# A change to a kernel

A Trainium2 kernel in raw Bass. Each change is traced through the code before it is run; then its result is given, and at the end why.

## The inputs

From the reference program:

~~~python
kernel_name = 'mk_macaron_d1_jaxref_r8_e040f0'
~~~

The reference program's inputs, by name, type and shape:

~~~text
L0_attn_batch: float32 [32, 256, 128]
L0_attn_W_qkv: float32 [128, 384]
L0_attn_u_qkv: float32 [384]
L0_attn_sigma_qkv: float32 [1]
L0_attn_W_proj: float32 [128, 128]
L0_attn_u_proj: float32 [128]
L0_attn_sigma_proj: float32 [1]
L0_ffn_waff: float32 [8, 128]
L0_ffn_W1: float32 [8, 128, 512]
L0_ffn_b1: float32 [8, 512]
L0_ffn_W2: float32 [8, 512, 128]
L0_ffn_b2: float32 [8, 128]
L0_ffn_affinity_threshold: float32 []
~~~

## The kernel

This version passes the check below. Parts that the changes do not touch are left out, as marked.

~~~python
import numpy as np
import concourse.bass as bass
from concourse import mybir
from contextlib import ExitStack
F32 = mybir.dt.float32
BF16 = mybir.dt.bfloat16
I32 = mybir.dt.int32
ALU = mybir.AluOpType
ACT = mybir.ActivationFunctionType
AX = mybir.AxisListType
P = 128
D = 128
E, F = 8, 512
FC = F // P
B, S = 32, 256
TPB = S // P
T = B * S
NT = T // P
# ... lines 19 to 23 left out
XW = D + 4
RANK, TOKEN = D + 2, D + 3
STRIDE = 66 * P
H, HD = 16, 8
HP = H // 2
NQ = 4
# ... lines 30 to 35 left out
class Mem:
# ... lines 37 to 48 left out
    def sb(self, name, shape, dt=F32):
        return self.ctx.enter_context(self.nc.sbuf_tensor(name, shape, dt))
    def ps(self, name, shape, dt=F32):
        size = int(np.prod(shape[1:]))
# ... lines 53 to 55 left out
    def sem(self, name):
        sem = self.ctx.enter_context(self.nc.semaphore(name))
# ... lines 58 to 285 left out
def token_stats(nc, m, io, c, x_dram):
    ctx = ExitStack()
    with ctx:
# ... lines 289 to 302 left out
        pad, bn_done, mv_done, var_done, rstd, xnorm_done, xn_done, tr, tr_out, num, num_out = (
# ... lines 304 to 307 left out
        def wait(eng, s, n):
            if n > 0:
                eng.wait_ge(s, n)
# ... lines 311 to 337 left out
        def _(act):
            act.wait_ge(pad, NX + 2)
            def numbers(b, k):
                act.wait_ge(num, b + 1)
                nc.scalar.activation(c.num[:, ds(b * TS, TS), :], p_n[k % 2][:, :, :], ACT.Copy).then_inc(num_out, 1)
            def step(b, k, first, last):
# ... lines 344 to 346 left out
                nc.scalar.activation(xn_t[k % 2][:, :], p_t[k % 2][:, :], ACT.Copy).then_inc(tr_out, 1)
# ... lines 348 to 355 left out
        def _(dve):
# ... lines 357 to 368 left out
            def norm(b, k):
                dve.wait_ge(rstd, b + 1)
                wait(dve, tr, (b - 1) * TS)
                for j in range(TS):
                    v.scalar_tensor_tensor(xn[k % 2][:, j, :], x_row[k][:, j, 0:D], x_row[k][:, j, D:D + 1],
                                           x_row[k][:, j, D + 1:D + 2].to_broadcast([P, D]), ALU.subtract, ALU.mult).then_inc(xn_done, 1)
# ... lines 375 to 382 left out
        def _(pe):
            def project(b, k):
                q = k % 2
                pe.wait_ge(tr_out, b + 1)
                wait(pe, num_out, b - 1)
# ... lines 388 to 406 left out
    c.identb, c.onesb, c.tri = (m.sb(n, [P, P], BF16) for n in ("identb", "onesb", "tri"))
    c.tie = m.sb("tie", [P, TPB, S])
    c.mask = m.sb("mask", [P, 4, P], BF16)
    c.iota, c.part, c.tile1, c.down = m.sb("iota", [P, P]), m.sb("part", [P, 1]), m.sb("tile1", [P, NT]), m.sb("down", [P, E])
# ... lines 411 to 413 left out
    c.waff_t, c.wnorm, c.thr = m.sb("waff_t", [P, E]), m.sb("wnorm", [P, E]), m.sb("thr", [P, 1])
# ... lines 415 to 428 left out
    c.hots = [m.sb(f"hots{k}", [P, 3 * TPB + 1, E], BF16) for k in range(2)]
# ... lines 430 to 433 left out
def route(nc, m, c, tag):
    ctx = ExitStack()
    with ctx:
        t = Mem(nc, ctx)
        def sb(name, shape, dt=F32):
            return t.sb(f"{tag}_{name}", shape, dt)
# ... lines 440 to 444 left out
        W = 32
        NV = 3
        INV_LAG, AHEAD = 3, 3
        den, aff, hot, weight, rest = (sb(n, [P, NT, E]) for n in ("den", "aff", "hot", "weight", "rest"))
        amax, wmax, rank = sb("amax", [P, NT]), sb("wmax", [P, NT]), sb("rank", [P, NT])
        cell = sb("cell", [P, 8])
        pieces, hots = sb("pieces", [P, TPB, B, W], BF16), sb("hots", [P, TPB, B, W], BF16)
        as_rows = [sb(f"asrows{g}", [P, 4, P], BF16) for g in range(NG)]
        beats = [sb(f"beats{k}", [P, S]) for k in range(2)]
        taken = sb("taken", [P, E, NT], BF16)
        total, before, place = (sb(n, [P, E, NT]) for n in ("total", "before", "place"))
# ... lines 456 to 471 left out
        aff_done, hi_done, rested, mid_done, lo_done, hot_done, hots_done = (
            sem(n) for n in ("aff", "hi", "rested", "mid", "lo", "hot", "hots"))
        tr, tr_out, scored, ranked = (sem(n) for n in ("tr", "tro", "scored", "ranked"))
# ... lines 475 to 482 left out
        def _(pool):
            g = nc.gpsimd
            g.memset(pieces[:, :, :, 3 * E:W], 0.0).then_inc(made, 1)
            g.memset(hots[:, :, :, 3 * E:W], 0.0).then_inc(made, 1)
# ... lines 487 to 496 left out
        def _(act):
            a = nc.scalar
            a.activation(iotab[:, :], c.iota[:, :], ACT.Copy).then_inc(iota_done, 1)
            act.wait_ge(made, 5)
            act.wait_ge(aff_done, 1)
            a.activation(piece(pieces, 0), aff[:, :, :].rearrange(by_batch, j=TPB), ACT.Copy).then_inc(hi_done, 1)
            act.wait_ge(rested, 1)
            a.activation(piece(pieces, 1), rest[:, :, :].rearrange(by_batch, j=TPB), ACT.Copy).then_inc(mid_done, 1)
# ... lines 505 to 507 left out
            for r in range(3):
                a.activation(piece(hots, r), hot[:, :, :].rearrange(by_batch, j=TPB), ACT.Copy).then_inc(hots_done, 1)
            def turned(g):
                act.wait_ge(tr, g + 1)
                a.activation(as_rows[g][:, :, :], ps_t[g % 2].bitcast(BF16)[:, 0:4 * P].rearrange("p (w n) -> p w n", w=4),
                             ACT.Copy).then_inc(tr_out, 1)
# ... lines 514 to 525 left out
        def _(pe):
            te = nc.tensor
            pe.wait_ge(sum_ask, 1)
            te.matmul(ps_sum, c.ones[:, :], cell[:, 0:1], start=True, stop=True).then_inc(sum_got, 1)
            pe.wait_ge(taken_done, 1)
            flat = taken[:, :, :].rearrange("p e t -> p (e t)")
            te.matmul(ps_n.rearrange("p e t -> p (e t)"), c.onesb[:, :], flat, start=True, stop=True).then_inc(counted, 1)
            te.matmul(ps_pre.rearrange("p e t -> p (e t)"), c.tri[:, :], flat, start=True, stop=True).then_inc(counted, 1)
            pe.wait_ge(lo_done, 1)
# ... lines 535 to 555 left out
            for g in range(NG):
# ... lines 557 to 559 left out
                for i in range(BG):
                    b = g * BG + i
                    if b >= NBANK:
                        pe.wait_ge(ranked, (b - NBANK + 1) * TPB)
# ... lines 564 to 573 left out
        def _(dve):
# ... lines 575 to 582 left out
            v.tensor_tensor(aff[:, :, :], c.num[:, :, :], den[:, :, :], ALU.mult).then_inc(aff_done, 1)
            dve.wait_ge(aff_done, 1)
            v.tensor_reduce(cell[:, 0:1], aff[:, :, :], axis=AX.XY, op=ALU.add).then_inc(sum_ask, 1)
# ... lines 586 to 588 left out
            v.tensor_tensor(rest[:, :, :].rearrange(by_batch, j=TPB), aff[:, :, :].rearrange(by_batch, j=TPB), piece(pieces, 0),
                            ALU.subtract).then_inc(rested, 1)
            s.step(v.tensor_tensor(weight[:, :, :], weight[:, :, :], bc(c.down[:, :], full, 1), ALU.mult))
            s.step(v.tensor_reduce(wmax[:, :], weight[:, :, :], axis=AX.X, op=ALU.max))
            v.tensor_tensor(hot[:, :, :], weight[:, :, :], bc(wmax[:, :], full, 2), ALU.is_equal).then_inc(hot_done, 1)
# ... lines 594 to 596 left out
            dve.wait_ge(mid_done, 1)
            v.tensor_tensor(piece(pieces, 2), rest[:, :, :].rearrange(by_batch, j=TPB), piece(pieces, 1), ALU.subtract).then_inc(lo_done, 1)
            dve.wait_ge(sum_got, 1)
            v.scalar_tensor_tensor(cell[:, 1:2], ps_sum, 1.0 / (T * E), c.thr[:, :], ALU.mult, ALU.subtract).then_inc(e_ask, 1)
# ... lines 601 to 619 left out
            def carry(g):
                dve.wait_ge(s_done, g + 1)
                dve.wait_ge(ranked, (g + 1) * TG)
                of = slice(g * TG, (g + 1) * TG)
                v.tensor_tensor(at_t[:, 2, of, :], at_s[:, of, :], bc(rank[:, of], [P, TG, NS], 2), ALU.mult).then_inc(rank_done, 1)
            for g in range(NG):
# ... lines 626 to 628 left out
                for b in range(g * BG, (g + 1) * BG):
                    dve.wait_ge(scored, b + 1)
                    for j in range(TPB):
                        n = b * TPB + j
                        if n >= 2:
                            dve.wait_ge(ranked, n - 1)
                        v.scalar_tensor_tensor(beats[j][:, :], ps_b[b % NBANK][:, j, :], amax[:, n:n + 1], c.tie[:, j, :],
                                               ALU.subtract, ALU.is_gt, accum_out=rank[:, n:n + 1]).then_inc(ranked, 1)
# ... lines 637 to 659 left out
def experts(nc, m, io, c, tag, y_dram, by_slot):
    ctx = ExitStack()
    with ctx:
# ... lines 663 to 681 left out
        xn_done, x_tr, x_tr_out, up, gelu, down, y_done, w1_done, kept = (
            sem(n) for n in ("xn", "xtr", "xtro", "up", "gelu", "down", "y", "w1", "kept"))
        blk = ctx.enter_context(nc.Block())
        rows = io["rows"]
        def wait(eng, s, n):
            if n > 0:
                eng.wait_ge(s, n)
# ... lines 689 to 701 left out
        def _(pool):
            def gather(j):
                s = (j // 2) % NR
                pool.indirect_dma_start(x_row[s][:, j % 2, :], None, rows,
                                        bass.IndirectOffsetOnAxis(ap=c.gidx[:, j:j + 1], axis=0)).then_inc(x_in[s], 16)
# ... lines 707 to 713 left out
            else:
                for j in range(NS):
# ... lines 716 to 718 left out
                    to = x_row[s][:, j % 2, TOKEN:TOKEN + 1].bitcast(I32)
# ... lines 720 to 722 left out
        def _(sp):
# ... lines 724 to 728 left out
            else:
                for j in range(NS):
# ... lines 731 to 735 left out
                    sp.dma_start(x_row[s][:, j % 2, :], io["buckets"][ds(first[j % IDS], P), :]).then_inc(x_in[s], 16)
# ... lines 737 to 739 left out
        def _(act):
            a = nc.scalar
            def turn_x(i):
                act.wait_ge(x_tr, 2 * i + 2)
                wait(act, up, 2 * (i - NX) + 2)
                a.activation(xn_t[i % NX][:, :, :], ps_x[i % 2], ACT.Copy).then_inc(x_tr_out, 1)
            def bend(j, e):
                act.wait_ge(up, j + 1)
                wait(act, down, j - NB + 1)
# ... lines 749 to 761 left out
        def _(pe):
            te = nc.tensor
            def turn_x(i):
                wait(pe, x_tr_out, i - 1)
                for j in (2 * i, 2 * i + 1):
                    pe.wait_ge(xn_done, j + 1)
                    te.transpose(ps_x[i % 2][:, j % 2, :], xn[j % NN][:, :], c.ident[:, :]).then_inc(x_tr, 1)
# ... lines 769 to 776 left out
            def contract(j, e):
# ... lines 778 to 784 left out
                last.then_inc(down, 1)
# ... lines 786 to 797 left out
        def _(dve):
# ... lines 799 to 807 left out
            def norm(j):
# ... lines 809 to 813 left out
                v.tensor_scalar(xn[j % NN][:, :], x[:, j % 2, 0:D], x[:, j % 2, D:D + 1], x[:, j % 2, D + 1:D + 2],
                                ALU.subtract, ALU.mult).then_inc(xn_done, 1)
# ... lines 816 to 818 left out
            def finish(i):
                s = i % NR
                dve.wait_ge(down, 2 * i + 2)
# ... lines 822 to 835 left out
def attention(nc, m, io, c, x_dram):
    ctx = ExitStack()
    with ctx:
        t = Mem(nc, ctx)
        sb = lambda n, s, dt=F32: t.sb(f"at_{n}", s, dt)
        sem = lambda n: t.sem(f"at_{n}")
        two = lambda n, s, dt=F32: [sb(f"{n}{k}", s, dt) for k in range(2)]
# ... lines 843 to 849 left out
        xa, xr, x2 = two("xa", [P, TPB, D + 2]), two("xr", [P, TPB, D]), [sb(f"x2{k}", [P, TPB, XW]) for k in range(NQ)]
# ... lines 851 to 853 left out
        xn2, x2t = two("xn2", [P, TPB, D]), two("x2t", [P, S])
# ... lines 855 to 860 left out
        mp, mt = two("mp", [P, TPB, 3, H], BF16), two("mt", [3 * H, S], BF16)
# ... lines 862 to 865 left out
        mr = t.ps("at_mr", [P, 2 * S])
        mi = [t.ps(f"at_mi{k}", [P, 2 * S]) for k in range(2)]
        qkd = [nc.dram_tensor(f"at_qkd{k}", (6 * P, S), BF16, kind="Internal").ap() for k in range(2)]
        xa_in, xr_in = ([sem(f"{n}{k}") for k in range(2)] for n in ("xa_in", "xr_in"))
        row_out = [sem(f"row_out{k}") for k in range(NQ)]
        qk_in, m_in = ([sem(f"{n}{k}") for k in range(NQ)] for n in ("qk_in", "m_in"))
        part_out = [sem(f"part_out{k}") for k in range(2)]
        (zeroed, mv1, bnd1, var1, rstd1, xn_done, xt_tr, xt_out, qk_mm, a_done, r_done, b_done, part_done,
         v_mm, v_out, pre_done, maxed, cuts, mp_done, mt_tr, mt_out, main_done, exped, masked, pv_done, ot_out,
         otr, rd, on_done, ont_tr, ont_out, proj_mm, x2_done, bnd2, mv2, var2, rstd2, xn2_done, x2t_tr, x2t_out, num_mm,
         num_out) = (sem(n) for n in (
             "zeroed mv1 bnd1 var1 rstd1 xn_done xt_tr xt_out qk_mm a_done r_done b_done part_done "
             "v_mm v_out pre_done maxed cuts mp_done mt_tr mt_out main_done exped masked pv_done ot_out "
             "otr rd on_done ont_tr ont_out proj_mm x2_done bnd2 mv2 var2 rstd2 xn2_done x2t_tr x2t_out num_mm "
             "num_out").split())
        kept = [sem(f"kept{k}") for k in range(2)]
        index_done = sem("index")
# ... lines 883 to 889 stand in the diff
        (size_done, den_done, rden_done, aff_done, summed, amax_done, hi_done, rested, mid_done, lo_done, weighed, wmax_done,
         hot_done, seen, turned, turned_out, spot_done, own_spot, spot_got, scored, ranked, token_done, to_done, blanked, made) = (
             sem(n) for n in (
                 "size den rden aff summed amax hi rested mid lo weighed wmax hot seen turned turned_out spot own_spot "
                 "spot_got scored ranked token to blanked made").split())
# ... lines 895 to 899 left out
        def wait(eng, s, n, most=None):
            n = n if most is None else min(n, most)
            if n > 0:
                eng.wait_ge(s, n)
        def dma_count(b, slots, each=1):
            return lambda k: b * (16 * each // slots) + (16 * each - (k % slots) * (16 * each // slots))
# ... lines 906 to 912 stand in the diff
            sp.wait_ge(zeroed, NZ)
            def turn(b, k, has):
                if has(0):
                    wait(sp, x2_done, b - 1)
                    wait(sp, kept[k % 2], dma_count(b, 2)(k))
                    sp.dma_start(xr[k % 2][:, :, :], x_v[:, ds(b, 1), :, :]).then_inc(xr_in[k % 2], 16)
                if has(3):
                    n, h = b + 3, (k + 1) % 2
                    wait(sp, part_done, n + 1)
                    wait(sp, main_done, (n - NQ + 1) * NP)
                    wait(sp, qk_in[(k + 1) % NQ], dma_count(n - 2, NQ, 12)(k + 1))
# ... lines 924 to 926 left out
                if has(1):
                    q = (k + 1) % NQ
                    wait(sp, mt_out, b + 2)
                    sp.dma_start(qs[q][ROWS:ROWS + 6, :, :], mt[q % 2][:, :].unsqueeze(1)).then_inc(m_in[q], 16)
                if has(3):
                    wait(sp, part_out[h], dma_count(n, 2, 2)(h))
                    q, src = (k + 3) % NQ, qkd[h].rearrange("(a g) n -> a g n", g=HP)
                    for r in range(2):
                        for row, size in ((0, 24), (24, 16), (40, 8)):
                            to, k0 = 48 * r + row, 48 * (r + 1) - size
                            sp.dma_start(kb[q][to:to + size, :, r, :], src[k0:k0 + size, :, :]).then_inc(qk_in[q], 16)
# ... lines 938 to 940 left out
            sp.dma_start(io["buckets"][E * STRIDE:E * STRIDE + P, :], c.blank[:, :]).then_inc(blanked, 16)
            run(turn)
            sp.wait_ge(blanked, 16)
            for k in range(NQ):
                sp.wait_ge(row_out[k], 32 * (B // NQ))
        @blk.gpsimd
        def _(pool):
# ... lines 948 to 953 left out
            def turn(b, k, has):
                for u in range(NP):
# ... lines 956 to 964 left out
                    if u in (2, 3) and has(4):
# ... lines 966 to 970 left out
                        pool.indirect_dma_start(xa[k % 2][:, j, 0:D], None, x_dram,
                                                bass.IndirectOffsetOnAxis(ap=index[k % 2][:, j:j + 1], axis=0)).then_inc(xa_in[k % 2], 16)
                    if u == 0 and has(-2):
                        n, q = b - 2, k % 2
                        wait(pool, var2, n + 1)
                        g.tensor_tensor(x2[(k - 2) % NQ][:, :, D + 1:D + 3], vare2[q][:, :, :], powers[:, :, :], ALU.pow).then_inc(rstd2, 1)
                        wait(pool, rstd2, n + 1)
# ... lines 978 to 1004 stand in the diff
                        wait(pool, seen, TPB * n)
# ... lines 1006 to 1013 stand in the diff
                        g.tensor_tensor(part[q][:, 2:4, :], rest[q][:, :].rearrange("p (a n) -> p a n", a=2), part[q][:, 1:5:3, :],
                                        ALU.subtract).then_inc(part_done, 1)
                    if u == 5 and has(1):
                        n, q = b + 1, (k + 1) % 2
                        wait(pool, maxed, (n + 1) * NP)
                        flat = mx[q][:, :, :, :].rearrange("p j r g -> p j (r g)")
                        g.tensor_copy(mp[q][:, :, 0, :], flat).then_inc(cuts, 1)
                        wait(pool, cuts, n * 3 + 1)
                        g.tensor_tensor(nr[q][:, :, :], flat, mp[q][:, :, 0, :], ALU.subtract).then_inc(cuts, 1)
                        wait(pool, cuts, n * 3 + 2)
                        g.tensor_copy(mp[q][:, :, 1, :], nr[q][:, :, :]).then_inc(cuts, 1)
                        wait(pool, cuts, n * 3 + 3)
                        g.tensor_tensor(mp[q][:, :, 2, :], nr[q][:, :, :], mp[q][:, :, 1, :], ALU.subtract).then_inc(mp_done, 1)
# ... lines 1027 to 1031 left out
        def _(act):
            a = nc.scalar
            act.wait_ge(zeroed, NZ)
            def turn(b, k, has):
                for u in range(NP):
# ... lines 1037 to 1040 left out
                    if u == 0 and has(3):
                        wait(act, xt_tr, (b + 4) * TPB)
                        a.activation(xt[(k + 1) % 2][:, :], mi[0][:, 0:S], ACT.Copy).then_inc(xt_out, 1)
                    if u == 3 and has(-2):
                        wait(act, x2t_tr, (b - 1) * TPB)
                        a.activation(x2t[k % 2][:, :], mi[1][:, 0:S], ACT.Copy).then_inc(x2t_out, 1)
                    if u == 2 and has(3):
# ... lines 1048 to 1050 left out
                        a.activation(part[h][:, 0:6:5, :], mi[0].rearrange("p (a n) -> p a n", a=2), ACT.Copy).then_inc(a_done, 1)
                    if u == 4 and has(-1):
                        wait(act, pv_done, b * PER_CG)
                        wait(act, otr, b - 2)
                        a.activation(ot[(k - 1) % 2][:, :, :].rearrange("p g q -> p (g q)"), po,
                                     ACT.Copy).then_inc(ot_out, 1)
                    if u == 4 and has(3):
                        h = (k + 1) % 2
                        wait(act, r_done, b + 4)
                        a.activation(part[h][:, 1:5:3, :], rest[h][:, :].rearrange("p (a n) -> p a n", a=2), ACT.Copy).then_inc(b_done, 1)
                    if u == 6 and has(3):
                        wait(act, v_mm, b + 4)
# ... lines 1063 to 1068 stand in the diff
                    if u == 8 and has(1):
                        q = (k + 1) % NQ
                        wait(act, mt_tr, b + 2)
                        wait(act, m_in[(q - 2) % NQ], dma_count(b - 1, NQ)(q - 2))
                        a.activation(mt[q % 2][:, :], mi[0].bitcast(BF16)[0:3 * H, 0:S], ACT.Copy).then_inc(mt_out, 1)
                    if u == 8 and has(-2):
# ... lines 1075 to 1084 stand in the diff
                    if u in (9, 10) and has(3):
                        n, q, h, r = b + 3, (k + 3) % NQ, (k + 1) % 2, u - 9
                        if r == 0:
                            wait(act, main_done, (n - NQ + 1) * NP)
                            wait(act, part_out[h], dma_count(n, 2, 2)(h))
                        src = qkd[h].rearrange("(a g) n -> a g n", g=HP)
                        for row, size in ((0, 24), (24, 16), (40, 8)):
                            to = 48 * r + row
                            act.dma_start(qs[q][to:to + size, :, :], src[48 * r:48 * r + size, :, :]).then_inc(qk_in[q], 16)
            run(turn)
        @blk.tensor
        def _(pe):
            te = nc.tensor
            def turn(b, k, has):
                def scores_by_query(o, v):
                    n, s, out = b + o, (k + o) % NQ, pp[v % 2]
                    if v == 0:
                        wait(pe, qk_in[s], dma_count(n, NQ, 12)(s))
                    wait(pe, maxed, n * NP + (v - 1))
                    if v < 4:
                        for w in range(2):
                            te.matmul(out[:, w * S:(w + 1) * S], qs[s][0:ROWS, 2 * v + w, 0:P], kb[s][0:ROWS, 2 * v + w, :, 0:P],
# ... lines 1107 to 1114 left out
                def scores_by_key(u):
                    s, out, quad, w = k, pm[u % 2], u // 3, u % 3
                    g, r = 4 * (quad // 2), quad % 2
                    if u == 0:
                        wait(pe, m_in[s], dma_count(b, NQ)(s))
# ... lines 1120 to 1129 left out
                def times_v(n, s, quad):
                    half, r = quad // 2, quad % 2
                    out, values = po, vp[s][:, :, :, :].rearrange("p j h w -> p j (h w)")
                    if quad == 0:
                        wait(pe, v_out, n + 1)
                        wait(pe, ot_out, n)
                    wait(pe, masked, n * NP + 3 * (quad + 1))
                    for w in range(3):
                        src = pt[3 * quad + w]
                        for i in range(2 if w < 2 else 4):
# ... lines 1140 to 1142 left out
                            last = te.matmul(out[32 * j:32 * j + 32, (half + 1) * S - cols:(half + 1) * S],
# ... lines 1144 to 1146 left out
                def small(u):
                    if u == 0 and has(3):
                        wait(pe, xn_done, (b + 4) * TPB)
                        wait(pe, mt_out, b + 1)
                        wait(pe, v_out, b + 3)
                        for j in range(TPB):
                            te.transpose(mi[0][:, j * P:(j + 1) * P], xn[(k + 1) % 2][:, j, :], c.ident[:, :]).then_inc(xt_tr, 1)
                    if u == 3 and has(-2):
                        wait(pe, xn2_done, (b - 1) * TPB)
                        for j in range(TPB):
                            te.transpose(mi[1][:, j * P:(j + 1) * P], xn2[k % 2][:, j, :], c.ident[:, :]).then_inc(x2t_tr, 1)
                    if u == 2 and has(3):
                        wait(pe, xt_out, b + 4)
                        te.matmul(mi[0][:, 0:S], c.wq[:, :], xt[(k + 1) % 2][:, :], start=True, stop=True)
# ... lines 1161 to 1173 stand in the diff
                        for w, of in enumerate((pieces[:, :, :, :].rearrange("p j r e -> p j (r e)"),
                                                c.hots[q][:, 0:3 * TPB, :].rearrange("p (j r) e -> p j (r e)", r=3))):
                            for j in range(TPB):
                                at = (2 * w + j) * P
                                last = te.transpose(mr.bitcast(BF16)[0:3 * E, at:at + P], of[:, j, :], c.identb[:, :])
                        last.then_inc(turned, 1)
                        spots = mr[:, S:S + TPB * E]
                        te.matmul(spots, c.tri[:, :], c.hots[q][:, 0:3 * TPB:3, :], start=True, stop=False, skip_group_check=True)
                        te.matmul(spots, c.onesb[:, :], c.hots[q][:, 3 * TPB, :].unsqueeze(1).to_broadcast([P, TPB, E]),
                                  start=False, stop=False, skip_group_check=True)
# ... lines 1184 to 1190 stand in the diff
                            last = te.matmul(mr[:, j * S:(j + 1) * S], as_rows[:, (TPB + j) * P:(TPB + j + 1) * P],
                                             as_rows[:, 0:S], start=True, stop=True)
                        last.then_inc(scored, 1)
                    if u == 5 and has(3):
                        wait(pe, r_done, b + 4)
                        for j in range(TPB):
                            last = te.matmul(mi[0][:, j * D:(j + 1) * D], xt[(k + 1) % 2][:, j * P:(j + 1) * P], c.wv[:, :],
                                             start=True, stop=True)
                        last.then_inc(v_mm, 1)
                    if u == 5 and has(-1):
                        wait(pe, ot_out, b)
                        wait(pe, x2t_out, b - 1)
                        for j in range(TPB):
                            for half in range(2):
                                at = (2 * j + half) * P
                                last = te.transpose(mi[1][:, at:at + P], ot[(k - 1) % 2][:, half, j * P:(j + 1) * P], c.ident[:, :])
                        last.then_inc(otr, 1)
                    if u == 7 and has(-1):
                        wait(pe, on_done, b)
# ... lines 1210 to 1228 stand in the diff
                            scores_by_query(o, v)
                    if has(0):
                        scores_by_key(u)
                    if u >= LAG and (u - LAG) % 3 == 2 and has(0):
                        times_v(b, k, (u - LAG) // 3)
                    if u < LAG and (u - LAG) % 3 == 2 and has(-1):
                        times_v(b - 1, (k - 1) % NQ, (NP - LAG + u) // 3)
# ... lines 1236 to 1238 left out
        def _(dve):
# ... lines 1240 to 1243 left out
            def statistics(n, x, bns, var, bnd, mv, done, keep):
                for j in range(TPB):
                    wait(dve, bnd, n * TPB + (j + 1))
                    v.bn_aggr(x[:, j, D:D + 2], bns[:, j, :]).then_inc(mv, 1)
                wait(dve, mv, n * TPB + TPB)
                if keep:
                    v.tensor_tensor(var[:, :, :], x[:, :, D + 1:D + 2].to_broadcast([P, TPB, 2]), c.eps[:, 0:TPB, :],
                                    ALU.add).then_inc(done, 1)
# ... lines 1252 to 1297 stand in the diff
            def normalise(out, x, done):
                for j in range(TPB):
                    v.scalar_tensor_tensor(out[:, j, :], x[:, j, 0:D], x[:, j, D:D + 1],
                                           x[:, j, D + 1:D + 2].to_broadcast([P, D]), ALU.subtract, ALU.mult).then_inc(done, 1)
            v.memset(c.hots[0][:, 3 * TPB, :], 0.0).then_inc(made, 1)
            v.memset(c.aff_sum[:, :, :], 0.0).then_inc(made, 1)
            v.memset(tiny[:, :, :], 1e-9).then_inc(made, 1)
            v.tensor_scalar(wnorm_d[:, :], c.wnorm[:, :], float(D) ** 0.5, None, ALU.mult).then_inc(made, 1)
            v.tensor_scalar(far[:, :, :], c.iota[:, 0:E].unsqueeze(1).to_broadcast([P, TPB, E]), float(STRIDE // P), None, ALU.mult).then_inc(made, 1)
            dve.wait_ge(made, NM)
            def turn(b, k, has):
                for u in range(NP):
                    if has(-2):
                        route_a(b - 2, k % 2, u)
                    if has(-3):
                        place_a(b - 3, (k - 3) % 2, u)
                    for o, w in QUERY_TILES[u]:
                        if has(o):
                            n, q = b + o, (k + o) % 2
                            wait(dve, pre_done, n * NP + (w + 1))
                            if w == 0:
                                wait(dve, mp_done, n - 1)
                            if w < 4:
                                out = mx[q][:, 0, :, 2 * w:2 * w + 2].rearrange("p r g -> p g r")
                                src = pp[w % 2].rearrange("p (g r q) -> p g r q", g=2, r=2)
                            else:
                                out, src = mx[q][:, 1, :, w - 4], pp[w % 2].rearrange("p (r q) -> p r q", r=2)
# ... lines 1325 to 1336 stand in the diff
                        normalise(xn2[k % 2], x2[(k - 2) % NQ], xn2_done)
                    if u == 3 and has(3):
                        h = (k + 1) % 2
                        wait(dve, a_done, b + 4)
                        wait(dve, part_done, b + 2)
                        v.tensor_tensor(rest[h][:, :].rearrange("p (a n) -> p a n", a=2), mi[0].rearrange("p (a n) -> p a n", a=2), part[h][:, 0:6:5, :],
                                        ALU.subtract).then_inc(r_done, 1)
                    if u == 5 and has(-1):
                        q = (k - 1) % 2
                        wait(dve, otr, b)
                        rows = mi[1].rearrange("p (x w) -> p x w", w=16)
                        v.reciprocal(rden[q][:, :, :].rearrange("p j h -> p (j h)"), rows[:, :, HD]).then_inc(rd, 1)
                        wait(dve, rd, b)
                        v.tensor_tensor(on[q][:, :, :].rearrange("p j (h d) -> p (j h) d", d=HD), rows[:, :, 0:HD],
                                        rden[q][:, :, :].rearrange("p j h -> p (j h)").unsqueeze(2).to_broadcast([P, TPB * H, HD]),
# ... lines 1352 to 1361 left out
                    if u == 9 and has(-1):
# ... lines 1363 to 1365 left out
                        wait(dve, row_out[(k - 1) % NQ], dma_count(b - 1 - NQ, NQ, 2)(k - 1))
# ... lines 1367 to 1376 left out
def settle(nc, m, io, c):
    ctx = ExitStack()
    with ctx:
        t = Mem(nc, ctx)
        sb = lambda n, s, dt=F32: t.sb(f"st_{n}", s, dt)
# ... lines 1382 to 1390 left out
        def blank_tails(eng, first):
# ... lines 1392 to 1394 left out
            for e in range(HALF):
                eng.dma_start(io["buckets"][ds(row[e], P), :], c.blank[:, :]).then_inc(tailed, 16)
# ... lines 1397 to 1408 left out
        def _(pe):
            te = nc.tensor
            te.matmul(ps_n, c.onesb[:, :], c.hots[B % 2][:, 3 * TPB, :], start=True, stop=True).then_inc(counted, 1)
            pe.wait_ge(sum_ask, 1)
            te.matmul(ps_sum[:, 0:1], c.ones[:, :], cell[:, 0:1], start=True, stop=True).then_inc(sum_got, 1)
# ... lines 1414 to 1418 left out
        def _(dve):
            v = nc.vector
            s = Steps(dve, vs)
            v.tensor_reduce(cell[:, 0:1], c.aff_sum[:, :, :], axis=AX.XY, op=ALU.add).then_inc(sum_ask, 1)
# ... lines 1423 to 1436 left out
            v.tensor_reduce(cols[:, 0:1], ended[:, 0:E - 1], axis=AX.X, op=ALU.add).then_inc(table, 1)
            dve.wait_ge(sum_got, 1)
            v.scalar_tensor_tensor(cell[:, 1:2], ps_sum[:, 0:1], 1.0 / (T * E), c.thr[:, :], ALU.mult, ALU.subtract).then_inc(e_ask, 1)
# ... lines 1440 to 1447 left out
def macaron(nc, io, out):
    ctx = ExitStack()
    with ctx:
        m = Mem(nc, ctx)
        c = consts(nc, m)
        io["rows"] = nc.dram_tensor("rows", (T, XW), F32, kind="Internal").ap()
        io["buckets"] = nc.dram_tensor("buckets", (E * STRIDE + P, XW), F32, kind="Internal").ap()
# ... lines 1455 to 1477 left out
def kernel(**inputs):
# ... lines 1479 to 1481 left out
    arrays, io = {}, {}
    for short, (name, shape) in _INS.items():
        a = np.ascontiguousarray(inputs[name]).reshape(shape)
        arrays[f"in_{short}_dram"] = a
        io[short] = nc.dram_tensor(f"in_{short}_dram", shape, mybir.dt.from_np(a.dtype), kind="ExternalInput").ap()
# ... lines 1487 to 1490 left out
~~~

## The check

Each version is built for the chip and then run in the instruction-level simulator with its race detector on. The run must end, and the outputs must be finite and agree with the reference within bounds. A version can fail by a data race, a semaphore race, a deadlock, NaN or inf, wrong values, a read of memory that it has not written, or a refusal by the build. The simulator fills memory that was never written with NaN and refuses most reads of bytes that still belong to an earlier tile.

## Change 1, to the kernel above

~~~diff
--- before.py
+++ after.py
@@ -883,7 +883,8 @@
         index = two("index", [P, TPB], I32)
         size, wnorm_d, tiny, far = two("size", [P, TPB]), sb("wnorm_d", [P, E]), sb("tiny", [P, TPB, E]), sb("far", [P, TPB, E], BF16)
         den, aff, rest_a = sb("den", [P, TPB, E]), sb("aff", [P, TPB, E]), sb("rest_a", [P, TPB, E])
-        amax, wmax, weight = two("amax", [P, TPB]), sb("wmax", [P, TPB]), sb("weight", [P, TPB, E])
+        nums = sb("nums", [P, TPB, E])
+        amax, wmax, weight = [sb(f"amax{k}", [P, TPB]) for k in range(NQ)], sb("wmax", [P, TPB]), sb("weight", [P, TPB, E])
         pieces, as_rows = sb("pieces", [P, TPB, 3, E], BF16), sb("as_rows", [3 * E, 2 * S], BF16)
         spot, spot_of, beats = sb("spot", [P, TPB, E]), two("spot_of", [P, TPB]), two("beats", [P, S])
         to = [sb(f"to{k}", [P, TPB], I32) for k in range(NQ)]
@@ -906,7 +907,7 @@
         def xa_count(b):
             return lambda k: b * 16 + (32 - (k % 2) * 16)
         def run(turn):
-            for b in range(-4, B + 3):
+            for b in range(-4, B + 2):
                 turn(b, b % NQ, lambda o, b=b: 0 <= b + o < B)
         @blk.sync
         def _(sp):
@@ -978,27 +979,18 @@
                         g.tensor_tensor(size[q][:, :], x2[(k - 2) % NQ][:, :, D + 1], x2[(k - 2) % NQ][:, :, D + 2], ALU.mult).then_inc(size_done, 1)
                     if u == 1 and has(-2):
                         g.tensor_copy(x2[(k - 2) % NQ][:, :, TOKEN].bitcast(I32), c.token[:, ds((b - 2) * TPB, TPB)]).then_inc(token_done, 1)
-                    if u == 4 and has(-3):
-                        q = (k - 3) % 2
-                        wait(pool, spot_got, b - 2)
-                        g.tensor_copy(to[(k - 3) % NQ][:, :], spot_of[q][:, :]).then_inc(to_done, 1)
-                    if u in (6, 7) and has(-3):
-                        n, q, j = b - 3, (k - 3) % 2, u - 6
-                        wait(pool, ranked, n * TPB + (j + 1))
-                        if j == 0:
-                            wait(pool, to_done, n + 1)
-                            wait(pool, token_done, n + 1)
-                        pool.indirect_dma_start(io["buckets"], bass.IndirectOffsetOnAxis(ap=to[(k - 3) % NQ][:, j:j + 1], axis=0),
-                                                x2[(k - 3) % NQ][:, j, :], None).then_inc(row_out[(k - 3) % NQ], 16)
-                    if u == 9 and has(-2):
+                    if u == 10 and has(-2):
                         wait(pool, hi_done, b - 1)
                         wait(pool, mid_done, b - 2)
                         g.tensor_tensor(rest_a[:, :, :], aff[:, :, :], pieces[:, :, 0, :], ALU.subtract).then_inc(rested, 1)
-                    if u == 10 and has(-2):
+                    if u == 11 and has(-2):
                         wait(pool, summed, b - 2)
                         g.tensor_tensor(c.aff_sum[:, :, :], c.aff_sum[:, :, :], aff[:, :, :], ALU.add).then_inc(summed, 1)
-                    if u == 11 and has(-2):
-                        n, q = b - 2, k % 2
+                    if u == 1 and has(-3):
+                        wait(pool, mid_done, b - 2)
+                        g.tensor_tensor(pieces[:, :, 2, :], rest_a[:, :, :], pieces[:, :, 1, :], ALU.subtract).then_inc(lo_done, 1)
+                    if u == 3 and has(-3):
+                        n, q = b - 3, (k - 3) % 2
                         upto = c.hots[1 - q][:, 3 * TPB, :]
                         wait(pool, hot_done, n + 1)
                         wait(pool, spot_done, n)
@@ -1006,8 +998,18 @@
                         g.tensor_tensor(upto, c.hots[q][:, 3 * TPB, :], c.hots[q][:, 0, :], ALU.add).then_inc(seen, 1)
                         wait(pool, seen, TPB * n + 1)
                         g.tensor_tensor(upto, upto, c.hots[q][:, 3, :], ALU.add).then_inc(seen, 1)
-                        wait(pool, mid_done, b - 1)
-                        g.tensor_tensor(pieces[:, :, 2, :], rest_a[:, :, :], pieces[:, :, 1, :], ALU.subtract).then_inc(lo_done, 1)
+                    if u == 10 and has(-3):
+                        q = (k - 3) % 2
+                        wait(pool, spot_got, b - 2)
+                        g.tensor_copy(to[(k - 3) % NQ][:, :], spot_of[q][:, :]).then_inc(to_done, 1)
+                    if u in (4, 6) and has(-4):
+                        n, j = b - 4, (u - 4) // 2
+                        wait(pool, ranked, n * TPB + (j + 1))
+                        if j == 0:
+                            wait(pool, to_done, n + 1)
+                            wait(pool, token_done, n + 1)
+                        pool.indirect_dma_start(io["buckets"], bass.IndirectOffsetOnAxis(ap=to[k][:, j:j + 1], axis=0),
+                                                x2[k][:, j, :], None).then_inc(row_out[k], 16)
                     if u == 5 and has(3):
                         q = (k + 1) % 2
                         wait(pool, b_done, b + 4)
@@ -1063,6 +1065,11 @@
                         wait(act, pv_done, b * PER_CG)
                         a.activation(vp[(k + 3) % NQ][:, :, :, 0:HD].rearrange("p j h d -> p (j h) d"),
                                      mi[0][:, 0:TPB * D].rearrange("p (h d) -> p h d", d=HD), ACT.Copy).then_inc(v_out, 1)
+                    if u == 7 and has(-2):
+                        wait(act, num_mm, b - 1)
+                        wait(act, aff_done, b - 2)
+                        a.activation(nums[:, :, :], mi[0][:, 0:TPB * E].rearrange("p (j e) -> p j e", e=E),
+                                     ACT.Copy).then_inc(num_out, 1)
                     if u == 7 and has(-1):
                         wait(act, ont_tr, b)
                         a.activation(ont[(k - 1) % 2][:, :], mi[1][:, 0:S], ACT.Copy).then_inc(ont_out, 1)
@@ -1075,10 +1082,10 @@
                         wait(act, aff_done, b - 1)
                         wait(act, turned, b - 2)
                         a.activation(pieces[:, :, 0, :], aff[:, :, :], ACT.Copy).then_inc(hi_done, 1)
-                    if u == 10 and has(-2):
+                    if u == 11 and has(-2):
                         wait(act, rested, b - 1)
                         a.activation(pieces[:, :, 1, :], rest_a[:, :, :], ACT.Copy).then_inc(mid_done, 1)
-                    if u == 1 and has(-3):
+                    if u == 6 and has(-3):
                         wait(act, spot_done, b - 2)
                         wait(act, scored, b - 3)
                         a.activation(as_rows[:, :], mr.bitcast(BF16)[0:3 * E, 0:2 * S], ACT.Copy).then_inc(turned_out, 1)
@@ -1161,13 +1168,14 @@
                         te.matmul(mi[0][:, S:2 * S], c.wk[:, :], xt[(k + 1) % 2][:, :], start=True, stop=True).then_inc(qk_mm, 1)
                     if u == 7 and has(-2):
                         wait(pe, x2t_out, b - 1)
-                        wait(pe, ranked, (b - 2) * TPB)
+                        wait(pe, v_out, b + 4, B)
                         for j in range(TPB):
-                            last = te.matmul(mr[:, j * E:(j + 1) * E], x2t[k % 2][:, j * P:(j + 1) * P], c.waff_t[:, :],
+                            last = te.matmul(mi[0][:, j * E:(j + 1) * E], x2t[k % 2][:, j * P:(j + 1) * P], c.waff_t[:, :],
                                              start=True, stop=True)
                         last.then_inc(num_mm, 1)
-                    if u == 0 and has(-3):
+                    if u == 4 and has(-3):
                         q = (k - 3) % 2
+                        wait(pe, ranked, (b - 3) * TPB)
                         wait(pe, hot_done, b - 2)
                         wait(pe, lo_done, b - 2)
                         wait(pe, seen, TPB * (b - 3))
@@ -1184,7 +1192,7 @@
                         te.matmul(spots, c.onesb[:, :], far[:, :, :], start=False, stop=False, skip_group_check=True)
                         te.matmul(mr[:, S + E:S + 2 * E], c.onesb[:, :], c.hots[q][:, 0, :], start=False, stop=True,
                                   skip_group_check=True).then_inc(spot_done, 1)
-                    if u == 3 and has(-3):
+                    if u == 9 and has(-3):
                         wait(pe, turned_out, b - 2)
                         wait(pe, own_spot, b - 2)
                         for j in range(TPB):
@@ -1210,19 +1218,20 @@
                         for j in range(TPB):
                             last = te.transpose(mi[1][:, j * P:(j + 1) * P], on[(k - 1) % 2][:, j, :], c.ident[:, :])
                         last.then_inc(ont_tr, 1)
-                    if u == 8 and has(1):
-                        wait(pe, mp_done, b + 2)
-                        wait(pe, v_out, b + 4, B)
-                        for j in range(TPB):
-                            last = te.transpose(mi[0].bitcast(BF16)[0:3 * H, j * P:(j + 1) * P],
-                                                mp[(k + 1) % 2][:, j, :, :].rearrange("p t h -> p (t h)"), c.identb[:, :])
-                        last.then_inc(mt_tr, 1)
                     if u == 8 and has(-1):
                         wait(pe, ont_out, b)
                         for j in range(TPB):
                             last = te.matmul(mi[1][:, j * D:(j + 1) * D], ont[(k - 1) % 2][:, j * P:(j + 1) * P], c.wproj[:, :],
                                              start=True, stop=True)
                         last.then_inc(proj_mm, 1)
+                    if u == 8 and has(1):
+                        wait(pe, mp_done, b + 2)
+                        wait(pe, v_out, b + 4, B)
+                        wait(pe, num_out, b - 1)
+                        for j in range(TPB):
+                            last = te.transpose(mi[0].bitcast(BF16)[0:3 * H, j * P:(j + 1) * P],
+                                                mp[(k + 1) % 2][:, j, :, :].rearrange("p t h -> p (t h)"), c.identb[:, :])
+                        last.then_inc(mt_tr, 1)
                 for u in range(NP):
                     for o, v in QUERY_TILES[u]:
                         if has(o):
@@ -1252,46 +1261,46 @@
                 else:
                     v.tensor_tensor(var[:, :], x[:, :, D + 1], c.eps[:, 0:TPB, 0], ALU.add).then_inc(done, 1)
             def route_a(n, q, u):
-                if u == 6:
-                    wait(dve, den_done, n * TPB + TPB)
+                if u == 4:
+                    wait(dve, size_done, n + 1)
+                    v.tensor_tensor(den[:, :, :], wnorm_d[:, :].unsqueeze(1).to_broadcast([P, TPB, E]),
+                                    size[q][:, :].unsqueeze(2).to_broadcast([P, TPB, E]), ALU.mult).then_inc(den_done, 1)
+                if u == 5:
+                    wait(dve, den_done, TPB * n + TPB)
                     v.reciprocal(den[:, :, :], den[:, :, :]).then_inc(rden_done, 1)
                 if u == 8:
-                    wait(dve, num_mm, n + 1)
+                    wait(dve, num_out, n + 1)
                     wait(dve, rden_done, n + 1)
                     wait(dve, rested, n)
                     wait(dve, summed, n)
-                    v.tensor_tensor(aff[:, :, :], mr[:, 0:TPB * E].rearrange("p (j e) -> p j e", e=E), den[:, :, :],
-                                    ALU.mult).then_inc(aff_done, 1)
-                if u == 9:
+                    v.tensor_tensor(aff[:, :, :], nums[:, :, :], den[:, :, :], ALU.mult).then_inc(aff_done, 1)
+            def route_b(n, q, u):
+                if u == 4:
+                    wait(dve, den_done, TPB * n + 1)
+                    v.tensor_tensor(den[:, :, :], den[:, :, :], tiny[:, :, :], ALU.add).then_inc(den_done, 1)
+            def place_a(n, q, u):
+                if u == 0:
+                    wait(dve, aff_done, n + 1)
+                    v.tensor_reduce(amax[n % NQ][:, :], aff[:, :, :], axis=AX.X, op=ALU.max).then_inc(amax_done, 1)
+                if u == 1:
+                    wait(dve, weighed, TPB * n + TPB)
+                    v.tensor_reduce(wmax[:, :], weight[:, :, :], axis=AX.X, op=ALU.max).then_inc(wmax_done, 1)
+                if u == 8:
+                    wait(dve, turned_out, n + 1)
+                    v.tensor_tensor(spot[:, :, :], mr[:, S:S + TPB * E].rearrange("p (j e) -> p j e", e=E),
+                                    c.hots[q][:, 0:3 * TPB:3, :], ALU.mult).then_inc(own_spot, 1)
+            def place_b(n, q, u):
+                if u == 0:
                     wait(dve, amax_done, n + 1)
                     for j in range(TPB):
-                        v.scalar_tensor_tensor(weight[:, j, :], aff[:, j, :], amax[q][:, j:j + 1], c.down[:, :],
+                        v.scalar_tensor_tensor(weight[:, j, :], aff[:, j, :], amax[n % NQ][:, j:j + 1], c.down[:, :],
                                                ALU.is_equal, ALU.mult).then_inc(weighed, 1)
-                if u == 10:
+                if u == 1:
                     wait(dve, wmax_done, n + 1)
                     v.tensor_tensor(c.hots[q][:, 0:3 * TPB, :].rearrange("p (j r) e -> p j r e", r=3),
                                     weight[:, :, :].unsqueeze(2).to_broadcast([P, TPB, 3, E]),
                                     wmax[:, :].unsqueeze(2).unsqueeze(3).to_broadcast([P, TPB, 3, E]), ALU.is_equal).then_inc(hot_done, 1)
-            def route_b(n, q, u):
-                if u == 1:
-                    wait(dve, size_done, n + 1)
-                    v.tensor_tensor(den[:, :, :], wnorm_d[:, :].unsqueeze(1).to_broadcast([P, TPB, E]),
-                                    size[q][:, :].unsqueeze(2).to_broadcast([P, TPB, E]), ALU.mult).then_inc(den_done, 1)
-                if u == 2:
-                    wait(dve, den_done, 2 * n + 1)
-                    v.tensor_tensor(den[:, :, :], den[:, :, :], tiny[:, :, :], ALU.add).then_inc(den_done, 1)
                 if u == 8:
-                    wait(dve, aff_done, n + 1)
-                    v.tensor_reduce(amax[q][:, :], aff[:, :, :], axis=AX.X, op=ALU.max).then_inc(amax_done, 1)
-                if u == 9:
-                    wait(dve, weighed, n * TPB + TPB)
-                    v.tensor_reduce(wmax[:, :], weight[:, :, :], axis=AX.X, op=ALU.max).then_inc(wmax_done, 1)
-            def place_a(n, q, u):
-                if u == 2:
-                    wait(dve, turned_out, n + 1)
-                    v.tensor_tensor(spot[:, :, :], mr[:, S:S + TPB * E].rearrange("p (j e) -> p j e", e=E),
-                                    c.hots[q][:, 0:3 * TPB:3, :], ALU.mult).then_inc(own_spot, 1)
-                if u == 3:
                     wait(dve, own_spot, n + 1)
                     wait(dve, to_done, n - 1)
                     v.tensor_reduce(spot_of[q][:, :], spot[:, :, :], axis=AX.X, op=ALU.add).then_inc(spot_got, 1)
@@ -1325,12 +1334,14 @@
                             v.tensor_reduce(out, src, axis=AX.X, op=ALU.max).then_inc(maxed, 1)
                     if has(-2):
                         route_b(b - 2, k % 2, u)
-                    for j in range(TPB if u == 4 and has(-3) else 0):
-                        n, q = b - 3, (k - 3) % 2
+                    if has(-3):
+                        place_b(b - 3, (k - 3) % 2, u)
+                    if u in (0, 1) and has(-4):
+                        n, j = b - 4, u
                         wait(dve, scored, n + 1)
                         wait(dve, ranked, n * TPB + j)
-                        v.scalar_tensor_tensor(beats[j][:, :], mr[:, j * S:(j + 1) * S], amax[q][:, j:j + 1], c.tie[:, j, :],
-                                               ALU.subtract, ALU.is_gt, accum_out=x2[(k - 3) % NQ][:, j, RANK:RANK + 1]).then_inc(ranked, 1)
+                        v.scalar_tensor_tensor(beats[j][:, :], mr[:, j * S:(j + 1) * S], amax[k][:, j:j + 1], c.tie[:, j, :],
+                                               ALU.subtract, ALU.is_gt, accum_out=x2[k][:, j, RANK:RANK + 1]).then_inc(ranked, 1)
                     if u == 2 and has(-2):
                         wait(dve, rstd2, b - 1)
                         wait(dve, x2t_tr, (b - 3) * TPB)
~~~

### Trace

1. Inventory, in the diff's order.
- Buffers: `nums` [P,TPB,E] is added, and `amax` goes from two slots to NQ=4.
- `run`: the range goes from `range(-4, B + 3)` to `range(-4, B + 2)`.
- Pool: `to` moves to u 10, the scatter from `has(-3)` to `has(-4)` at u 4 and 6, `rested`/`summed` to u 10/11, and `lo_done`/`seen` to has(-3) at u 1/3.
- ACT: a new copy `mi[0]` -> `nums` (`num_out`) at u 7; `mid` moves to u 11, `turned_out` to u 6.
- PE: the num matmul goes from `mr` to `mi[0]`; spots move from u 0 to u 4, scores from u 3 to u 9; the `mt` transposes come after the projection and gain a wait on `num_out`.
- DVE: route_a, route_b, place_a and a new place_b; ranking goes to `has(-4)` at u 0 and 1, with `amax[k]` and `x2[k]`.

2. Space and operands. `nums` and two more `amax` slots add TPB·E·4 + 2·TPB·4 = 64 + 16 bytes per partition before padding, which is small. The new ACT copy reads PSUM and writes SBUF in fp32, both legal for ScalarE. The product in route_a now has both inputs in SBUF, also legal. `nums` is written by ACT before its first read: `wait(dve, num_out, n + 1)`. `place_b` is the remaining new name, and the diff defines it before its call.

3. `mi[0]` at a middle trip, b=10. PE at u 7 waits `v_out` ≥ 14, so ACT has finished reading the v product of batch 13. It then writes num for n=8. ACT waits `num_mm` ≥ 9 and copies. The mt transposes wait `num_out` ≥ 9, so num of n=8 has been read before mt overwrites it. At b=11, u 0, the xt transposes wait `mt_out` ≥ 12, which is the mt made at b=10. The bank passes hand to hand.

4. Does the same bank stay ordered in the tail, where has(3) is false from b=29? At b=29, PE at u 0 waits `m_in` for batch 29. SP sends that only after `mt_out` ≥ 30, the mt made at b=28. So num for n=27 comes after that read. At b=32 has(1) and has(0) are both false. The num matmul waits `x2t_out` ≥ 31, which ACT raises at u 3 of turn 32, behind its `nums` copy of turn 31. The Trainium skill's PSUM page gives ScalarE a strict FIFO queue, so that increment follows the earlier copy. Ordered.

5. `nums` rewrite: ACT waits `aff_done` ≥ b−2 before the copy for n=b−2, so the multiply for every earlier batch has read it. Closed by that wait.

6. `mr` at b=10, n=7. PE at u 4 waits `ranked` ≥ 14, so batches 0 to 6 are ranked; batch 6 is ranked on DVE at u 0 and 1 of this same turn. That ranking waits `scored` ≥ 7, issued by PE at u 9 of turn 9. ACT at u 6 waits `spot_done` ≥ 8. DVE's own_spot at u 8 waits `turned_out` ≥ 8. PE at u 9 waits `turned_out` and `own_spot` ≥ 8. The chain goes forward in u, and no cycle appears among the printed waits.

7. `pieces` and `rest_a`. Lo for n=7 at b=10 waits `mid_done` ≥ 8. Rested for n=8 at u 10 follows lo on Pool and waits `hi_done` ≥ 9 and `mid_done` ≥ 8. Hi for n=8 waits `turned` ≥ 8, so the transposes of n=7 have read `pieces`. Those transposes wait `lo_done` ≥ 8. Closed.

8. `aff` and `weight`. `aff` for n=8 is written on DVE at u 8 after `rested` and `summed` ≥ 8. Its readers in place_a and place_b for n=7 precede it on DVE at u 0 and are followed by `weighed` and `wmax_done` waits at u 1. The `hots` write for n=8 must follow the Pool read (seen) for n=6. Own_spot of n=7 came earlier on DVE behind `turned_out`, hence behind spot_done of 7, whose PE group waits `seen` ≥ 14. Ordered.

9. Slots under `has(-4)`. n=b−4 gives n%4 = b%4 = k, so `amax[k]`, `to[k]`, `x2[k]` and `row_out[k]` are batch n's slots, matching `amax[n % NQ]` and `(k - 3) % NQ` one turn earlier. The next write of `x2[k]` is batch b at turn b+1, behind `dma_count(b - 1 - NQ, NQ, 2)`, that is (n//4+1)·32 on its slot. Good.

10. Does the shortened range still drain a pipeline made one turn deeper? B=32. The old last turn was b=34, where has(-3) gave n=31. The new last turn is b=33. There has(-4) tests 29, and has(-3) tests 30. So ranking and scatter run for n=0 to 29 only. Reaching n=31 through has(-4) needs b=35. Batches 30 and 31 are never ranked or scattered, and batch 31 gets no has(-3) work at all.

11. Who waits for those scatters? After `run(turn)`, SP executes `sp.wait_ge(row_out[k], 32 * (B // NQ))` for each k, a target of 256. Each batch adds 2 × 16 = 32 to its slot.
- Slots 0 and 1: batches 0,4,…,28 and 1,5,…,29 are eight each, 256.
- Slot 2: batches 2,6,…,26 are seven, 224.
- Slot 3: batches 3,7,…,27 are seven, 224.
SP waits on `row_out[2]` for 256 and stops at 224. The one printed increment of `row_out` is the scatter's `.then_inc(row_out[k], 16)`, and the same constant was met exactly by the old range with 32 batches.

12. Could something earlier stop it? The waits of turns up to b=33 ask only for work of turns that exist: at b=33, `ranked` ≥ 60 from PE for n=30 is met by n=29 ranked at u 0 and 1. So the engines reach the end and SP alone hangs, with the attention block never closing. Wrong bucket rows and a short count in `c.hots` would follow, but only past that wait.

13. Weighing: the reordered accesses are closed by their waits, and no race stands in the printed lines. The short loop leaves `row_out[2]` and `row_out[3]` at 224 of 256 on every schedule. The forecast is a hang at SP's final wait.

Verdict before the run: it deadlocks (chance of passing: 2 in 100).

### Result

The version deadlocked.

~~~text
DeadlockException: Deadlock detected!
simulate(): machine quiescent with 5 timeline(s) still parked — deadlock:
  Core 0: SP is stuck at I-9774 (EventSemaphore, just after kernel.py:919): at_row_out2 (Sem199) is 224 and must be >= 256. Everything found on this core that adds to it has run; PL I-12074 (DMACopy, kernel.py:1011) is the last in program order.
  Core 0: ACT is stuck at I-23125 (EventSemaphore, just after kernel.py:1087): barrier_Pool_Activation_PE_DVE_SP_release (Sem97) is 0 and must be >= 1. PL I-23134 (EventSemaphore, just before kernel.py:47) would add 4, but comes 1 instruction after I-23133, where PL is stuck; 6 more instructions would add to it.
  Core 0: DVE is stuck at I-23129 (EventSemaphore, just after kernel.py:1306): barrier_Pool_Activation_PE_DVE_SP_release (Sem97) is 0 and must be >= 1. PL I-23134 (EventSemaphore, just before kernel.py:47) would add 4, but comes 1 instruction after I-23133, where PL is stuck; 6 more instructions would add to it.
  Core 0: PL is stuck at I-23133 (EventSemaphore, just before kernel.py:47): barrier_Pool_Activation_PE_DVE_SP_gather (Sem96) is 3 and must be >= 4. SP I-23130 (Drain) would add 1, but comes 2 instructions after I-9774, where SP is stuck; 24 more instructions would add to it.
  Core 0: PE is stuck at I-23127 (EventSemaphore, just after kernel.py:1199): barrier_Pool_Activation_PE_DVE_SP_release (Sem97) is 0 and must be >= 1. PL I-23134 (EventSemaphore, just before kernel.py:47) would add 4, but comes 1 instruction after I-23133, where PL is stuck; 6 more instructions would add to it.
~~~

## Trying a fix

Steps 10 and 11 found this fault: SP's `at_row_out2` at 224 of 256 is the seven-batch slot, and the other four engines are parked only at the block's barrier behind it. A repair must supply the turns up to b=35, where `has(-4)` reaches batch 31.

~~~diff
--- before.py
+++ after.py
@@ -908,5 +908,5 @@
             return lambda k: b * 16 + (32 - (k % 2) * 16)
         def run(turn):
-            for b in range(-4, B + 2):
+            for b in range(-4, B + 4):
                 turn(b, b % NQ, lambda o, b=b: 0 <= b + o < B)
         @blk.sync
~~~

Turn 34 now transposes, scores and places batch 31 and scatters batch 30; turn 35 ranks and scatters batch 31. Each `row_out` slot then gets eight batches of 32, which is 256. At b=34 PE asks `ranked` ≥ 62, met by batch 30 at u 0 and 1. The last `seen` write leaves the total in `c.hots[0]`, which `settle` reads. The risk is a fault in the last turns or wrong values, both hidden until now; the printed guards make it small. Chance of passing: 90 in 100.

The patched version passed the check.

The run confirms that the two extra turns let every batch be scattered and that turns 34 and 35 bring no new failure in the simulator; the patched version was not run on a chip. The patch cures the fault: the missing scatters are issued, and it gives up only the shortened range. The try's "the seven-batch slot" is one of two: slots 2 and 3 both stop at seven batches in the failing version.

## Why change 1 failed

The rule comes from the code's own arithmetic: a loop whose stages are all issued inside it must run until its most negative offset reaches the last batch, so has(-4) needs b=B+3. The old range ended at b=B+2, just enough for has(-3), and that met SP's final wait. On a chip the semaphore would stay short as well: the Trainium skill's page on debugging hangs lists unsatisfiable semaphore waits as a cause.

The trace in hindsight. Steps 10 and 11 decided it, and their counts hold.

Step 12 is false in "SP alone hangs": five timelines are parked, four of them at the barrier behind SP. Its `ranked` ≥ 60 holds, 30 batches of two.

The result settles step 6's doubt about an earlier cycle: none stopped the run first. The patched version, which differs from the failing one only in the range, supports the closures of steps 3 to 9, in the simulator only. Step 12 also puts the short `c.hots` count past SP's wait, but the count was already short when SP hung, as batch 31 got no `seen` work; only its read in `settle` was never reached. In the patched version batch 31 is added too.

To carry over. When a change moves a pipeline stage to a later turn, such as from `has(-3)` to `has(-4)`, work out the loop's last trip and count the stage's increments per slot against the final wait.
